# A change to a kernel

A Trainium2 kernel in Tile. Each change is traced through the code before it is run; then its result is given, and at the end why.

## The kernel

This version passes the check below.

~~~python
from collections import namedtuple
from contextlib import ExitStack
from math import ceil, sqrt
import concourse.bass as bass
import concourse.tile as tile
from concourse import mybir
from concourse._compat import with_exitstack
F32 = mybir.dt.float32
BF16 = mybir.dt.bfloat16
I32 = mybir.dt.int32
U8 = mybir.dt.uint8
AF = mybir.ActivationFunctionType
OP = mybir.AluOpType
AX = mybir.AxisListType
PSUM = bass.MemoryType.PSUM
DRAM = bass.MemoryType.DRAM
DVE = mybir.EngineType.DVE
ACT = mybir.EngineType.Activation
SP = mybir.EngineType.SP
Part = namedtuple("Part", "tensor others")
P = 128
D = 64
HE = 256
GE = 2 * HE
W = 42
DW = D + W
PIECES = 3
NB = 512
K = 4
AHEAD = 3
CHUNKS = 7
HEAD = 64
FIRST_ROWS = 8
FREE = 3
REST = 7
SPREADS = 5
LAGS = dict(xcopy=1, z=2, exps=3, softplus=4, layer2=5, message=6, sums=7, window=8)
BUFS = AHEAD + LAGS["window"] + 1
GATE = AHEAD + 2
FETCH = 3
PACE = "landing"
PAUSE = {}
COLUMNS = (8, 16)
BASES = 4
COLUMNS_FROM = 8
XH_PARTS = 4
CUTOFF = 5.0
EPS = 1e-5
LN2 = 0.6931471805599453
BIG = 30.0
def node_blocks(N):
    first = N % NB
    assert N > NB and first % 2 == 0 and first <= HE
    sizes = ([first] if first else []) + [NB] * (N // NB)
    return [(sum(sizes[:i]), n) for i, n in enumerate(sizes)]
def block_steps(N, NG):
    steps = []
    for at, n in node_blocks(N):
        share = sqrt(min(1.0, (at + n) / N))
        spread = sqrt(share * (1.0 - share) / (NG * GE))
        steps.append(ceil(NG * (share + SPREADS * spread)))
    return steps
def slots_by_columns(NG):
    slots, taken = [], set()
    for queue in (1, 0):
        columns, n = COLUMNS[queue], 0
        for g in range(NG - 2):
            if columns and (g - 1 - COLUMNS_FROM) * columns >= (n + 1) * P and not {g - 1, g, g + 1} & taken:
                slots.append((queue, g, queue + 1))
                taken.add(g)
                n += 1
    return sorted(slots)
def column_columns(NG):
    queues = [queue for queue, _, _ in slots_by_columns(NG)]
    return [-(-queues.count(queue) // columns) * columns if columns else 0 for queue, columns in enumerate(COLUMNS)]
def chunk_of(i, NCH):
    c = i - LAGS["z"] + CHUNKS
    return c if i >= LAGS["z"] and c < NCH else None
def nodes_ready(g, NCH):
    return min(NCH, CHUNKS * (1 + max(0, (g - FETCH - 1 - LAGS["z"]) // CHUNKS))) * P
@with_exitstack
def gnn_resnorm_kernel(ctx: ExitStack, tc: tile.TileContext, a: dict, out: bass.AP, E: int):
    nc = tc.nc
    x = a["x"]
    N = x.shape[0]
    NG = a["eT"].shape[1]
    NR = a["dst_h"].shape[1]
    NH = 2 * NG
    NCH = a["xT"].shape[1]
    NBL = -(-N // NB)
    WIDE = max(NBL * NB, N - 1 + W)
    assert NCH * P >= N - 1 + W and NR * P >= NH and 8 * D * N < 2**24
    half_n = a["xh"].shape[1]
    xh_at = nc.sbuf_base + -nc.sbuf_base % 32
    nc.alloc_sbuf_tensor("arena", [P, half_n], F32)
    xh = nc.alloc_sbuf_tensor_at("xh", [P, 4 * half_n], U8, offset=xh_at).ap()
    assert xh_at + 4 * half_n < 2**16
    const = ctx.enter_context(tc.tile_pool(name="const", bufs=1, side="right"))
    dram = ctx.enter_context(tc.tile_pool(name="dram", bufs=1, space=DRAM))
    inner = ctx.enter_context(ExitStack())
    loads = inner.enter_context(tc.tile_pool(name="loads", bufs=2, side="right"))
    work = inner.enter_context(tc.tile_pool(name="work", bufs=2, side="right"))
    psum = ctx.enter_context(tc.tile_pool(name="psum", bufs=2, space=PSUM))
    def z_tile():
        return psum.tile([P, 2, NB], F32, name="z")
    def gh_tile():
        return psum.tile([P, NB], F32, name="gh")
    def tx_tile():
        return psum.tile([P, NB], F32, name="tx")
    table = dram.tile([P * NCH, 2 * D], F32, name="table")
    src_i = const.tile([P, NG, K], I32, name="src_i")
    rel = const.tile([P, NG, K], F32, name="rel")
    cut = const.tile([P, NG, K], F32, name="cut")
    base_i = const.tile([33, NR * P], I32, name="base_i")
    far_i = const.tile([1, 1], I32, name="far_i")
    sums = const.tile([P, WIDE], F32, name="sums")
    sizes = {"ident": P, "least": NR, "most": NR, "wnb": 2 * D, "iota": K * W, "we1": 2 * D, "we2": 2 * D, "wn2": D,
             "ws1": 4 * D, "ws2": 2 * D, "bs1": 1}
    consts = const.tile([P, sum(sizes.values())], F32, name="consts")
    packed, at = {}, 0
    for name, n in sizes.items():
        packed[name] = consts[:, at : at + n]
        at += n
    FIRST = P + 2 * NR + 2 * D
    ident, least, most, wn2 = (packed[name] for name in ("ident", "least", "most", "wn2"))
    wnb = packed["wnb"][: D + 1, :]
    iota = packed["iota"].rearrange("p (k w) -> p k w", k=K)
    we1, we2, ws2 = (packed[name].rearrange("p (h d) -> p h d", h=2) for name in ("we1", "we2", "ws2"))
    ws1 = packed["ws1"].rearrange("p (q o d) -> p q o d", q=2, o=2)
    one = const.tile([P, 1], F32, name="one")
    half = const.tile([P, 1], F32, name="half")
    eps = const.tile([P, 1], F32, name="eps")
    ones3 = const.tile([PIECES, HE], BF16, name="ones3")
    be3 = const.tile([PIECES, 2, D], BF16, name="be3")
    row3 = const.tile([PIECES, 2, K, D], BF16, name="row3")
    rs3 = const.tile([PIECES, K, D], BF16, name="rs3")
    slots = slots_by_columns(NG)
    by_columns = {(g, k) for _, g, k in slots}
    columns_of = column_columns(NG)
    columns_at = const.tile([P, sum(columns_of)], I32, name="columns_at")
    pause = const.tile([P, max(PAUSE.values(), default=1)], F32, name="pause")
    wn1_twice = const.tile([P, 2 * D], F32, name="wn1_twice")
    wns = const.tile([DW, REST, 2, 2 * D], F32, name="wns")
    xgs, eTs = {}, {}
    made = {}
    def note(key, ins):
        made.setdefault(key, []).append(ins)
        return ins
    def behind(ins, *keys):
        for key in keys:
            for other in made.get(key, []):
                tc.add_manual_dep(ins.ins, other.ins.name,
                                  mybir.DependencyInfo(mybir.DependencyClass.Sync, mybir.DependencyReason.DATA),
                                  reason="one place of a step takes its waits")
    table_bytes = table.rearrange("(o n) d -> o (n d)", o=1).bitcast(U8)
    def padding(g, k):
        return g * GE + k % 2 * HE + k // 2 * P >= E
    def gather(g):
        xgs[g] = loads.tile([P, K, P], F32, name="xg", bufs=BUFS)
        xg, needs, n = xgs[g], [("transposes", g - GATE)], 0
        if PACE == "landing":
            needs.append(("last", g - 1))
        for k in range(K):
            if padding(g, k) or (g, k) in by_columns:
                nc.vector.memset(xg[:, k, :D], 0.0)
                continue
            ins = note(("gather", g), nc.gpsimd.indirect_dma_start(
                out=xg[:, k, :D], out_offset=None, in_=x,
                in_offset=bass.IndirectOffsetOnAxis(ap=src_i[:, g, k : k + 1], axis=0)))
            behind(ins, *needs)
            needs, n = [], n + 1
        made["last", g] = [ins]
        if PACE == "pause" and g > FREE:
            nc.gpsimd.memset(pause[:, : PAUSE[n]], 0.0)
    bases = {}
    def load(g):
        old = ("transposes", g - GATE)
        if g % 2 == 0:
            n = min(2, NG - g)
            both = loads.tile([P, 2, HE], F32, name="eT", bufs=4)
            behind(note(("load", g), nc.sync.dma_start(both[:, :n], a["eT"][:, g : g + n, :])), old)
            for j in range(n):
                eTs[g + j] = both[:, j]
            _, at = nc.values_load_multi_w_load_instructions(
                base_i[32:33, 2 * g : 2 * g + 4], engines=[SP], min_val=0, max_val=8 * D * (N - 1),
                skip_runtime_bounds_check_because="they were clamped to these bounds")
            bases[g], bases[g + 1] = at[:2], at[2:]
        for h in range(2):
            behind(note(("load", g), nc.sync.dma_start(
                wns[D:DW, g % REST, h, :].bitcast(U8),
                table_bytes[:, bass.ds(bases[g][h], 8 * D * W)].rearrange("o (w f) -> (o w) f", w=W))), old)
    engines = ((nc.vector, DVE), (nc.scalar, ACT))
    own = [[slot for slot in slots if slot[0] == queue] for queue in range(2)]
    column_tiles, side_tiles, chosen_columns = {}, {}, {}
    column_at, columns_done, whole, chosen_next = [[], []], [0, 0], [], []
    def columns_left(i, queue):
        return len(own[queue]) * P - columns_done[queue] if i >= COLUMNS_FROM else 0
    def read_columns(i, queue):
        if columns_left(i, queue) <= 0:
            return
        n, count = columns_done[queue], COLUMNS[queue]
        p, q = (n // count) % P, queue * columns_of[0] + n // (count * P) * count
        column_at[queue] = nc.values_load_multi_w_load_instructions(
            columns_at[p : p + 1, q : q + count], engines=[engines[queue][1]], min_val=xh_at,
            max_val=xh_at + 4 * (half_n - 1), skip_runtime_bounds_check_because="src holds rows of x")[1]
    def columns(i, queue, pool):
        count = min(COLUMNS[queue], columns_left(i, queue))
        for j in range(count):
            m, r = divmod(columns_done[queue] + j, P)
            slot = own[queue][m]
            if r == 0:
                column_tiles[slot] = pool.tile([P, P], F32, name=f"column{queue}", bufs=2)
                side_tiles[slot] = pool.tile([P, P], I32, name=f"side{queue}", bufs=2)
                at = slots.index(slot)
                nc.sync.dma_start(side_tiles[slot], a["sides"][at : at + 1, :].rearrange("o p -> (o p)")
                                  .partition_broadcast(P))
            copy = nc.vector.tensor_copy if queue == 0 else nc.scalar.copy
            copy(column_tiles[slot].bitcast(U8)[:, 4 * r : 4 * r + 4], xh[:, bass.ds(column_at[queue][j] - xh_at, 4)])
            if r == P - 1:
                whole.append(slot)
        columns_done[queue] += max(count, 0)
    def choose(pool):
        ready = list(chosen_next)
        chosen_next[:] = whole
        del whole[:]
        for slot in ready:
            queue, g, k = slot
            chosen_columns[g, k] = pool.tile([P, P], F32, name=f"chosen{queue}", bufs=2)
            for h, op in enumerate((OP.is_lt, OP.is_ge)):
                part = slice(h * D, (h + 1) * D)
                nc.vector.scalar_tensor_tensor(chosen_columns[g, k][part], side_tiles[slot][part], float(half_n),
                                               column_tiles[slot][part], op, OP.mult)
    xTs, zs, us, cs, ss, ghs, hs, msgs, scs = ({} for _ in range(9))
    def onehot(g):
        last = nc.vector.tensor_tensor(xgs[g][:, :, D:DW], iota, rel[:, g, :].to_broadcast([P, K, W]), OP.is_equal)
        note(("onehot", g), last)
    def transposes(g, *needs):
        tx = tx_tile()[:DW].rearrange("f (k e) -> f k e", k=K)
        for k in range(K):
            ins = nc.tensor.transpose(tx[:, k, :], xgs[g][:, k, :DW], ident)
            if k == 0:
                behind(ins, *needs)
        note(("transposes", g), ins)
        xTs[g] = tx
    def xcopy(g):
        xT = work.tile([DW, K, P], F32, name="xT")
        note(("xcopy", g), nc.scalar.copy(xT, xTs[g]))
        xTs[g] = xT.rearrange("f (t h) e -> f h t e", h=2)
    def layer1_bias(g, *needs):
        first = nc.tensor.matmul(zs[g][:, 0, :HE], be3.rearrange("q h d -> q (h d)"), ones3, start=True, stop=False,
                                 skip_group_check=True)
        behind(first, *needs)
    def layer1_edge(g):
        nc.tensor.matmul(zs[g][:, 0, :HE], we1.rearrange("a h d -> a (h d)"), eTs[g], start=False, stop=True,
                         skip_group_check=True)
    def layer1_node(g):
        for h in range(2):
            zn = zs[g][:, h, HE * (1 - h) : HE * (2 - h)]
            chosen = [t for t in range(2) if (g, 2 * t + h) in by_columns]
            nc.tensor.matmul(zn, wns[:, g % REST, h, :], xTs[g][:, h], start=True, stop=not chosen,
                             skip_group_check=True)
            for t in chosen:
                nc.tensor.matmul(zn[:, t * P : (t + 1) * P], wn1_twice, chosen_columns[g, 2 * t + h], start=False,
                                 stop=True, skip_group_check=True)
    def z_of(g):
        return zs[g].rearrange("p b e -> p (b e)")[:, : 3 * HE]
    def exps(g):
        us[g] = work.tile([P, 3 * HE], F32, name="u")
        nc.scalar.activation(us[g], z_of(g), AF.Exp)
    def logs(g):
        nc.scalar.activation(us[g], us[g], AF.Ln, bias=one)
    def zcopy(g):
        cs[g] = work.tile([P, 3 * HE], F32, name="c")
        nc.vector.tensor_copy(cs[g], z_of(g))
    def softplus(g):
        ss[g] = work.tile([P, 3, 2, P], F32, name="s")
        nc.vector.scalar_tensor_tensor(ss[g].rearrange("p i t e -> p (i t e)"), us[g], BIG, cs[g], OP.min, OP.max)
    def busy(z):
        nc.tensor.matmul(z, we1.rearrange("a h d -> a (h d)"), ident, start=True, stop=True, skip_group_check=True)
    def busy_before_node(g):
        busy(zs[g][:, 1, :P])
    def layer2_bias(g):
        gh = gh_tile()
        busy(gh[:, :P])
        nc.tensor.matmul(gh, ones3[:, :P], row3.rearrange("q i k d -> q (i k d)"), start=True, stop=False,
                         skip_group_check=True)
        ghs[g] = gh.rearrange("p (i k d) -> p i k d", i=2, k=K)
    def layer2_edge(g):
        v = ghs[g].rearrange("p i (t h) d -> p i t h d", t=2)
        for t in range(2):
            nc.tensor.matmul(v[:, 0, t], ss[g][:, 0, t, :], we2, start=False, stop=False, skip_group_check=True)
    def layer2_node(g):
        for h in range(2):
            for t in range(2):
                nc.tensor.matmul(ghs[g][:, 1, 2 * t + h, :], ss[g][:, 1 + h, t, :], wn2, start=False,
                                 stop=h == 1 and t == 1, skip_group_check=True)
    def layer2(g):
        layer2_edge(g)
        layer2_node(g)
    def hcut(g):
        hs[g] = work.tile([P, K, D], F32, name="h", bufs=1)
        nc.vector.tensor_mul(hs[g], ghs[g][:, 1], cut[:, g, :].to_broadcast([P, K, D]))
    def message(g):
        msgs[g] = work.tile([P, K, D], F32, name="msg")
        nc.vector.tensor_mul(msgs[g], ghs[g][:, 0], hs[g])
    def scatter(g, sc):
        for t in range(2):
            ins = nc.tensor.matmul(sc, msgs[g][:, 2 * t : 2 * t + 2, :].rearrange("p h f -> p (h f)"),
                                   xgs[g][:, 2 * t : 2 * t + 2, D:DW], start=t == 0, stop=t == 1, skip_group_check=True)
        note(("scatter", g), ins)
        scs[g] = sc
    window_at = {}
    def window_bases(g):
        g -= g % BASES
        _, at = nc.values_load_multi_w_load_instructions(
            base_i[0:1, 2 * g : 2 * (g + BASES)], engines=[DVE], min_val=0, max_val=N - 1,
            skip_runtime_bounds_check_because="they were clamped to these bounds")
        for j in range(BASES):
            window_at[g + j] = at[2 * j : 2 * j + 2]
    def window(g):
        if g not in window_at:
            window_bases(g)
        for h in range(2):
            part = sums[h * D : (h + 1) * D, bass.ds(window_at[g][h], W)]
            nc.vector.tensor_add(part, part, scs[g][h * D : (h + 1) * D, h * W : (h + 1) * W])
    def node_block(first, n, pool):
        nq = -(-n // HE)
        p = min(P, n // 2)
        t = {}
        rows = slice(first, first + n)
        def tile3(name):
            return pool.tile([P, 2, 2, D], F32, name=name, bufs=3)[:p, :nq]
        def small(name):
            return pool.tile([P, 2, 2], F32, name=name, bufs=2)[:p, :nq]
        def take():
            t["y"] = tile3("y")
            nc.sync.dma_start(t["y"], x[rows, :].rearrange("(q p k) d -> p q k d", q=nq, k=2))
            t["sums"] = pool.tile([P, 2, HE], F32, name="block", bufs=2)[:, :nq]
            nc.vector.tensor_copy(t["sums"], sums[:, first : first + nq * HE].rearrange("f (q e) -> f q e", q=nq))
            t["l"], t["zb"] = (pool.tile([P, HE], F32, name=name, bufs=2) for name in ("l_s", "zb"))
        def hidden(j):
            part = slice(j * P, (j + 1) * P)
            def tensor(z):
                t["z", j] = z
                for q in range(nq):
                    nc.tensor.matmul(z, ws1[:, q].rearrange("f o d -> f (o d)"), t["sums"][:, q, part], start=q == 0,
                                     stop=q == nq - 1, skip_group_check=True)
            def clamp():
                nc.vector.tensor_scalar(t["l"][:, part], t["z", j], packed["bs1"], BIG, OP.add, OP.min)
                nc.vector.tensor_scalar(t["zb"][:, part], t["z", j], packed["bs1"], None, OP.add)
            return Part(tensor, clamp)
        def center():
            mean = small("mean")
            nc.vector.tensor_reduce(mean, t["y"], AX.X, OP.add)
            nc.vector.scalar_tensor_tensor(t["y"], mean.to_broadcast([p, nq, 2, D]), -1.0 / D, t["y"], OP.mult, OP.add)
        def logs():
            nc.scalar.activation(t["l"], t["l"], AF.Exp)
            nc.scalar.activation(t["l"], t["l"], AF.Ln, bias=half, scale=0.5)
        def ssp():
            nc.vector.scalar_tensor_tensor(t["l"], t["zb"], -LN2, t["l"], OP.add, OP.max)
        def layer2(q):
            def tensor(z):
                slots = t["l"].rearrange("f (p k) -> f k p", k=2)
                t["u", q] = u = z[:p].rearrange("p (k d) -> p k d", k=2)
                nc.tensor.matmul(z[:p], ones3[:, :p], rs3.rearrange("q k d -> q (k d)")[:, : 2 * D], start=True,
                                 stop=False, skip_group_check=True)
                for k in range(2):
                    nc.tensor.matmul(u[:, k, :], slots[:, k, :p], ws2[:, q, :], start=False, stop=k == 1,
                                     skip_group_check=True)
            def add():
                y = t["y"][:, q]
                nc.vector.scalar_tensor_tensor(y, y, 2.0, t["u", q], OP.mult, OP.add)
            return Part(tensor, add)
        def square():
            t["y2"] = tile3("y2")
            nc.scalar.activation(t["y2"], t["y"], AF.Square)
        def variance():
            t["v"] = small("var")
            nc.vector.tensor_reduce(t["v"], t["y2"], AX.X, OP.add)
        def root():
            t["r"] = small("rstd")
            nc.scalar.activation(t["r"], t["v"], AF.Ln, bias=eps[:p], scale=1.0 / D)
            nc.scalar.activation(t["r"], t["r"], AF.Exp, scale=-0.5)
        def scale():
            v, r = small("scaled"), t["r"]
            nc.vector.tensor_scalar(v, t["v"], 1.0 / D, EPS, OP.mult, OP.add)
            nc.vector.tensor_mul(v, v, r)
            nc.vector.scalar_tensor_tensor(v, v, -0.5, r, OP.mult, OP.mult)
            nc.vector.scalar_tensor_tensor(r, v, 1.5, r, OP.add, OP.mult)
            nc.vector.tensor_mul(t["y"], t["y"], r.to_broadcast([p, nq, 2, D]))
        def store():
            nc.sync.dma_start(out[rows, :].rearrange("(q p k) d -> p q k d", q=nq, k=2), t["y"])
        return [(0, Part(None, take)), (1, hidden(0)), (1, hidden(1)), (1, Part(None, center)),
                (1, Part(None, logs)), (1, Part(None, ssp)), (1, layer2(0))] + [(1, layer2(q)) for q in range(1, nq)] + [
                (2, Part(None, square)), (1, Part(None, variance)), (1, Part(None, root)), (1, Part(None, scale)),
                (2, Part(None, store))]
    def node_part(part):
        if part.tensor:
            part.tensor(gh_tile()[:, :P])
        part.others()
    with tc.manual_schedule():
        cols = a["src_l"].rearrange("p (g k) -> p g k", k=K)
        prep = inner.enter_context(tc.tile_pool(name="prep", bufs=1, side="right"))
        assert NCH % CHUNKS == 0 and CHUNKS <= 2 * K and NCH * P <= WIDE and 2 * HEAD <= P
        xTcs = {}
        ends = WIDE - NR * HE
        assert ends - 2 * NR * P >= 2 * CHUNKS * P
        dst_h = sums[:, ends:].rearrange("p (r e) -> p r e", r=NR).bitcast(I32)
        spread = sums[:, ends - NR * P : ends].rearrange("p (r q) -> p r q", r=NR)
        base_b = sums[:, ends - 2 * NR * P : ends - NR * P]
        by_node = table.rearrange("(c p) f -> p c f", p=P)
        tbs, t = {}, {}
        def load_x(m):
            xTcs[m] = loads.tile([D + 1, CHUNKS, P], F32, name="xTc", bufs=2)
            nc.sync.dma_start(xTcs[m], a["xT"][:, m * CHUNKS : (m + 1) * CHUNKS, :])
        brow = prep.tile([1, 4, D], F32, name="brow")
        columns_i = prep.tile([P, sum(columns_of)], I32, name="columns_i")
        dist = cut.rearrange("p g k -> p (g k)")
        dst_i = rel.bitcast(I32)
        targets = a["dst_l"].rearrange("p (g k) -> p g k", k=K)
        nc.sync.dma_start(src_i[:, :FIRST_ROWS, :], cols[:, :FIRST_ROWS, :])
        nc.scalar.dma_start(dst_h, a["dst_h"])
        load_x(0)
        nc.scalar.dma_start(consts[:, :FIRST], a["consts"][:, :FIRST])
        nc.sync.dma_start(src_i[:, FIRST_ROWS:HEAD, :], cols[:, FIRST_ROWS:HEAD, :])
        nc.sync.dma_start(dst_i[:, :HEAD, :], targets[:, :HEAD, :])
        nc.scalar.dma_start(consts[:, FIRST:], a["consts"][:, FIRST:])
        nc.scalar.dma_start(brow.rearrange("o i d -> o (i d)"), a["biases"])
        nc.sync.dma_start(dist, a["dist_l"])
        nc.sync.dma_start(wns[:D].rearrange("f r h o -> f (r h) o"),
                          a["Wn1"][:D, :].rearrange("f (r o) -> f r o", r=1).to_broadcast([D, 2 * REST, 2 * D]))
        load_x(1)
        nc.vector.memset(one, 1.0)
        nc.vector.memset(half, 0.5)
        nc.vector.memset(eps, EPS)
        nc.vector.memset(ones3, 1.0)
        ones = prep.tile([P, P], F32, name="ones")
        nc.vector.memset(ones, 1.0)
        units = prep.tile([1, PIECES, PIECES], BF16, name="units")
        nc.vector.memset(units, 0.0)
        for q in range(PIECES):
            nc.vector.memset(units[:, q, q : q + 1], 1.0)
        nln2 = prep.tile([P, 1], F32, name="nln2")
        nc.vector.memset(nln2, -LN2)
        steep = prep.tile([P, 1], F32, name="steep")
        nc.vector.memset(steep, 5.0 * (CUTOFF - 1.5))
        def piece():
            return loads.tile([P, CHUNKS, 2 * D], F32, name="tb", bufs=2)
        def clear(first, last):
            nc.vector.memset(sums[:, first * P : WIDE if last == NCH else last * P], 0.0)
        tb = piece()
        ps = z_tile().rearrange("p b (k f) -> p (b k) f", k=K)
        for c in range(CHUNKS):
            nc.tensor.matmul(ps[:, c, :], xTcs[0][:, c, :], wnb, start=True, stop=True)
        nc.scalar.copy(tb, ps[:, :CHUNKS, :])
        nc.sync.dma_start(by_node[:, :CHUNKS], tb)
        low = prep.tile([P, NR], F32, name="low")
        def lowest(first, last):
            part = low[:, first:last]
            nc.vector.tensor_reduce(part, dst_h[:, first:last], AX.X, OP.min)
            nc.vector.tensor_scalar(part, part, 0.0, None, OP.max)
            nc.vector.tensor_tensor(part, part, most[:, first:last], OP.min)
            n = last - first
            nc.vector.tensor_tensor(spread[:, first:last],
                                    ident.rearrange("p (r q) -> p r q", r=1).to_broadcast([P, n, P]),
                                    part.to_broadcast([P, n, P]), OP.mult)
        def everywhere(first, last):
            for r in range(first, last, K):
                n = min(K, last - r)
                ps = gh_tile()[:, : n * P]
                nc.tensor.matmul(ps, ones, spread[:, r : r + n].rearrange("p r q -> p (r q)"), start=True, stop=True)
                nc.vector.tensor_copy(base_b[:, r * P : (r + n) * P], ps)
            part = slice(first * P, last * P)
            nc.vector.tensor_copy(base_i[:1, part], base_b[:1, part])
            nc.vector.tensor_scalar(base_i[32:33, part], base_b[32:33, part], float(8 * D), None, OP.mult)
        def relative(first, last):
            nc.vector.tensor_copy(rel[:, first:last], dst_i[:, first:last])
            for h in range(2):
                r = rel[:, first:last, 2 * h : 2 * h + 2]
                nc.vector.tensor_sub(r, r, base_b[:, 2 * first : 2 * last].rearrange("p (g h) -> p g h", h=2))
        lowest(0, 1)
        everywhere(0, 1)
        relative(0, HEAD)
        ps = gh_tile()
        for i, w in enumerate((we2[:D, 0, :], wn2)):
            n = w.shape[0]
            nc.tensor.matmul(ps[:1, i * D : (i + 1) * D], nln2[:n], w, start=True, stop=True)
        nc.vector.tensor_add(brow[:, 1:3, :], brow[:, 1:3, :], ps[:1, : 2 * D].rearrange("o (i d) -> o i d", d=D))
        mean = prep.tile([P, 3], F32, name="mean_w")
        nc.vector.tensor_reduce(mean[:, :2], ws2, AX.X, OP.add)
        nc.vector.tensor_reduce(mean[:1, 2:], brow[:, 3, :], AX.X, OP.add)
        nc.vector.scalar_tensor_tensor(ws2, mean[:, :2].to_broadcast([P, 2, D]), -1.0 / D, ws2, OP.mult, OP.add)
        nc.vector.scalar_tensor_tensor(brow[:, 3, :], mean[:1, 2:].to_broadcast([1, D]), -1.0 / D, brow[:, 3, :],
                                       OP.mult, OP.add)
        pieces = prep.tile([1, PIECES, 4 * D], BF16, name="pieces")
        flat = brow.rearrange("o i d -> o (i d)")
        for q in range(PIECES):
            nc.vector.tensor_copy(pieces[:, q, :], flat)
            if q < PIECES - 1:
                nc.vector.tensor_sub(flat, flat, pieces[:, q, :])
        ps = gh_tile()[:PIECES, : 4 * D]
        for q in range(PIECES):
            nc.tensor.matmul(ps, units[:, q, :], pieces[:, q, :], start=q == 0, stop=q == PIECES - 1)
        ps = ps.rearrange("q (i d) -> q i d", i=4)
        for k in range(2):
            nc.vector.tensor_copy(be3[:, k, :], ps[:, 0, :])
        for k in range(K):
            nc.vector.tensor_copy(row3[:, :, k, :], ps[:, 1:3, :])
            nc.vector.tensor_copy(rs3[:, k, :], ps[:, 3, :])
        nc.scalar.activation(dist, dist, AF.Sigmoid, bias=steep, scale=-5.0)
        nc.scalar.preload_act_table_set("natural_log_exp_and_others")
        def places():
            upper = prep.tile([P, sum(columns_of)], F32, name="upper")
            nc.vector.tensor_scalar(upper, columns_i, float(half_n), float(-half_n), OP.is_ge, OP.mult)
            nc.vector.tensor_tensor(columns_i, columns_i, upper, OP.add)
            nc.vector.tensor_scalar(columns_at, columns_i, 4.0, float(xh_at), OP.mult, OP.add)
        def rest_of_bases():
            lowest(1, NR)
        def highest():
            high = prep.tile([P, NR], F32, name="high")
            nc.vector.tensor_reduce(high, dst_h, AX.X, OP.max)
            nc.vector.tensor_sub(high, high, low)
            nc.vector.tensor_scalar(high, high, float(1 - W), None, OP.add)
            early = prep.tile([P, NR], F32, name="early")
            nc.vector.tensor_sub(early, least, low)
            nc.vector.tensor_max(high, high, early)
            span = t["span"] = prep.tile([P, 1], F32, name="span")
            nc.vector.tensor_reduce(span, high, AX.X, OP.max)
        def far():
            ps = gh_tile()
            nc.tensor.transpose(ps[:1, :P], t["span"], ident)
            most_far = prep.tile([1, 1], F32, name="far")
            nc.vector.tensor_reduce(most_far, ps[:1, :P], AX.X, OP.max)
            nc.vector.tensor_scalar(far_i, most_far, 0.0, None, OP.is_gt)
        def load_xh(i):
            part = slice(half_n * i // XH_PARTS, half_n * (i + 1) // XH_PARTS)
            nc.sync.dma_start(xh.bitcast(F32)[:, part], a["xh"][:, part])
        def load_wn1():
            for h in range(2):
                nc.sync.dma_start(wn1_twice[h * D : (h + 1) * D, :], a["Wn1"][:D, :])
        def chunk(c, z):
            if c % CHUNKS == 0:
                tbs[c // CHUNKS] = piece()
            nc.tensor.matmul(z, xTcs[c // CHUNKS][:, c % CHUNKS, :], wnb, start=True, stop=True, skip_group_check=True)
        def keep_chunk(c, z):
            nc.scalar.copy(tbs[c // CHUNKS][:, c % CHUNKS, :], z)
            if c % CHUNKS == CHUNKS - 1:
                nc.sync.dma_start(by_node[:, c + 1 - CHUNKS : c + 1], tbs[c // CHUNKS])
        beside = {0: [lambda: nc.sync.dma_start(src_i[:, HEAD:, :], cols[:, HEAD:, :])],
                  1: [lambda: nc.sync.dma_start(columns_i, a["columns"]), load_wn1, lambda: load_xh(0),
                      lambda: lowest(1, NR)],
                  2: [lambda: load_xh(1), lambda: everywhere(1, NR)],
                  3: [lambda: load_xh(2), highest], 4: [lambda: load_xh(3), places, far],
                  6: [lambda: nc.sync.dma_start(dst_i[:, HEAD:, :], targets[:, HEAD:, :])]}
        for m in range(2, NCH // CHUNKS):
            beside.setdefault(m * CHUNKS + LAGS["z"] - CHUNKS - CHUNKS + 2, []).append(lambda m=m: load_x(m))
        parts_of_rest = 4
        for n in range(parts_of_rest):
            first, last_one = (HEAD + (NG - HEAD) * j // parts_of_rest for j in (n, n + 1))
            beside.setdefault(18 + 2 * n, []).append(lambda first=first, last_one=last_one: relative(first, last_one))
        with tc.tile_pool(name="finish", bufs=1) as finish:
            blocks = [[first, n, step, None, 0] for (first, n), step in zip(node_blocks(N), block_steps(N, NG))]
            kept, others = None, []
            lag = LAGS
            def at(f, g, *more):
                if 0 <= g < NG:
                    f(g, *more)
            clear(0, CHUNKS)
            i = -AHEAD
            while i < NG or blocks or others:
                zt = z_tile()
                n = i - lag["z"]
                if 0 <= n < NG:
                    zs[n] = zt
                spare = zt[:, 1, HE + 2 * W : HE + 2 * W + P]
                at(load, i + FETCH)
                at(gather, i + AHEAD)
                at(layer1_bias, n, ("load", n))
                at(scatter, i - lag["sums"], zt[:, 1, HE : HE + 2 * W])
                at(layer2_bias, i - lag["layer2"])
                at(layer2, i - lag["layer2"])
                at(layer1_edge, n)
                c, after = chunk_of(i, NCH), []
                started = [block for block in blocks if i >= block[2] + lag["sums"]]
                if c is not None:
                    chunk(c, spare)
                free = c is None
                now = []
                for block in started:
                    if block[3] is None:
                        block[3], block[4] = node_block(block[0], block[1], finish), i
                    while block[3]:
                        gap, part = block[3][0]
                        if i < block[4] + gap or part.tensor and not free:
                            break
                        block[3].pop(0)
                        block[4] = i
                        if part.tensor:
                            part.tensor(spare)
                            after.append(part.others)
                            free = False
                        else:
                            now.append(part.others)
                blocks = [block for block in blocks if block[3] is None or block[3]]
                if free and 0 <= n < NG:
                    busy_before_node(n)
                at(layer1_node, n)
                at(transposes, i, ("gather", i), ("onehot", i))
                at(xcopy, i - lag["xcopy"])
                at(exps, i - lag["exps"])
                at(logs, i - lag["exps"])
                if kept:
                    keep_chunk(*kept)
                kept = None if c is None else (c, spare)
                at(softplus, i - lag["softplus"])
                at(hcut, i - lag["message"])
                at(message, i - lag["message"])
                at(zcopy, i - lag["exps"])
                at(onehot, i + 1)
                at(window, i - lag["window"])
                for action in others + now:
                    action()
                others = after
                if c is not None:
                    clear(c, c + 1)
                for queue in (1, 0):
                    if 0 <= i < NG:
                        read_columns(i, queue)
                        columns(i, queue, finish)
                if 0 <= i < NG:
                    choose(finish)
                for action in beside.get(i, []):
                    action()
                i += 1
    inner.close()
    far = nc.values_load(far_i[0:1, 0:1], min_val=0, max_val=1,
                         skip_runtime_bounds_check_because="a comparison's result")
    with tc.If(far > 0), tc.tile_pool(name="outside", bufs=1) as o:
        iota_n = o.tile([P, NB], F32, name="iota_n")
        nc.gpsimd.iota(iota_n, pattern=[[1, NB]], base=0, channel_multiplier=0,
                       allow_small_or_imprecise_dtypes=True)
        wn1 = o.tile([P, 2 * D], F32, name="wn1")
        nc.sync.dma_start(wn1, a["Wn1"])
        bnc = o.tile([P, 1], F32, name="bnc")
        nc.sync.dma_start(bnc, a["bn1"].rearrange("(f o) -> f o", o=1))
        with tc.For_i(0, NG, 1) as g:
            index = [o.tile([P, K], I32, name=f"index{i}") for i in range(2)]
            nc.vector.tensor_copy(index[0], src_i[:, bass.ds(g, 1), :].rearrange("p o k -> p (o k)"))
            nc.sync.dma_start(index[1], a["dst_l"][:, bass.ds(g * K, K)])
            away = o.tile([P, K], F32, name="away")
            nc.vector.tensor_scalar(away, rel[:, bass.ds(g, 1), :].rearrange("p o k -> p (o k)"), float(W), None,
                                    OP.is_ge)
            cutg = o.tile([P, K], F32, name="cutg")
            nc.vector.tensor_copy(cutg, cut[:, bass.ds(g, 1), :].rearrange("p o k -> p (o k)"))
            nc.vector.tensor_mul(away, away, cutg)
            to = o.tile([P, K], F32, name="to")
            nc.vector.tensor_copy(to, index[1])
            e = o.tile([P, HE], F32, name="e")
            nc.sync.dma_start(e, a["eT"][:, bass.ds(g, 1), :].rearrange("p o e -> p (o e)"))
            xg = o.tile([P, K, 2, D], F32, name="xg2")
            for k in range(K):
                for i in range(2):
                    nc.gpsimd.indirect_dma_start(
                        out=xg[:, k, i, :], out_offset=None, in_=x,
                        in_offset=bass.IndirectOffsetOnAxis(ap=index[i][:, k : k + 1], axis=0))
            z = z_tile()
            for k in range(K):
                nc.tensor.transpose(z[:, 0, k * P : (k + 1) * P], xg[:, k].rearrange("p i d -> p (i d)"), ident)
            xT = o.tile([P, NB], F32, name="xT2")
            nc.vector.tensor_copy(xT, z[:, 0, :])
            z = z_tile()
            nc.tensor.matmul(z[:, 1, :HE], be3.rearrange("q h d -> q (h d)"), ones3, start=True, stop=False,
                             skip_group_check=True)
            nc.tensor.matmul(z[:, 1, :HE], we1.rearrange("a h d -> a (h d)"), e, start=False, stop=True,
                             skip_group_check=True)
            nc.tensor.matmul(z[:, 0, :], wn1, xT, start=True, stop=True)
            zf = o.tile([P, 3 * HE], F32, name="zf")
            nc.vector.tensor_scalar(zf[:, :NB], z[:, 0, :], bnc, None, OP.add)
            nc.vector.tensor_copy(zf[:, NB:], z[:, 1, :HE])
            s = o.tile([P, 3 * HE], F32, name="s2")
            nc.scalar.activation(s, zf, AF.Exp)
            nc.scalar.activation(s, s, AF.Ln, bias=one)
            nc.vector.scalar_tensor_tensor(s, s, BIG, zf, OP.min, OP.max)
            gh = gh_tile()
            v = gh.rearrange("p (i k d) -> p i k d", i=2, k=K)
            nc.tensor.matmul(gh, ones3[:, :P], row3.rearrange("q i k d -> q (i k d)"), start=True, stop=False,
                             skip_group_check=True)
            for t in range(2):
                nc.tensor.matmul(v[:, 0, 2 * t : 2 * t + 2, :], s[:, NB + t * P : NB + (t + 1) * P], we2,
                                 start=False, stop=False, skip_group_check=True)
            for k in range(K):
                nc.tensor.matmul(v[:, 1, k, :], s[:, k * P : (k + 1) * P], wn2, start=False, stop=k == K - 1,
                                 skip_group_check=True)
            h = o.tile([P, K, D], F32, name="h2")
            nc.vector.tensor_mul(h, v[:, 1], away.to_broadcast([P, K, D]))
            msg = o.tile([P, K, D], F32, name="msg2")
            nc.vector.tensor_mul(msg, v[:, 0], h)
            for b in range(NBL):
                oh = o.tile([P, K, NB], F32, name="oh2")
                ps = gh_tile()
                for k in range(K):
                    nc.vector.tensor_scalar(oh[:, k, :], iota_n, to[:, k : k + 1], None, OP.is_equal)
                    nc.tensor.matmul(ps[:D], msg[:, k, :], oh[:, k, :], start=k == 0, stop=k == K - 1)
                part = sums[:D, b * NB : (b + 1) * NB]
                nc.vector.tensor_add(part, part, ps[:D])
                nc.vector.tensor_scalar(to, to, float(-NB), None, OP.add)
        for block in node_blocks(N):
            for _, part in node_block(*block, o):
                node_part(part)
def layouts(inputs):
    import numpy as np
    x = np.asarray(inputs["x"])
    src, dst = (np.asarray(inputs[n]) for n in ("src", "dst"))
    dist = np.asarray(inputs["edge_weight1"])[:, 0]
    edge = np.asarray(inputs["edge_attr_64"])
    N, E = x.shape[0], src.shape[0]
    NG = -(-E // GE)
    NR = -(-2 * NG // P)
    NCH = -(-(N - 1 + W) // P)
    def padded(v, n, fill):
        return np.concatenate([v, np.full((n - v.shape[0],) + v.shape[1:], fill, v.dtype)])
    def lanes(v, fill):
        v = padded(v, NG * GE, fill).reshape(NG, 2, 2, P)
        return np.ascontiguousarray(v.transpose(3, 0, 2, 1).reshape(P, NG * K))
    out = {"x": np.ascontiguousarray(x)}
    out["src_l"] = lanes(src, 0)
    src_slots = out["src_l"].reshape(P, NG, K)
    slots = slots_by_columns(NG)
    out["sides"] = np.ascontiguousarray(np.stack([src_slots[:, g, k] for _, g, k in slots]))
    parts = []
    for queue, (count, n) in enumerate(zip(COLUMNS, column_columns(NG))):
        if n:
            v = np.concatenate([src_slots[:, g, k] for q, g, k in slots if q == queue])
            parts.append(padded(v, P * n, 0).reshape(-1, P, count).transpose(1, 0, 2).reshape(P, n))
    out["columns"] = np.ascontiguousarray(np.concatenate(parts, axis=1))
    half_n = -(-N // 2)
    out["xh"] = np.ascontiguousarray(np.concatenate([x[:half_n].T, padded(x[half_n:], half_n, 0.0).T]))
    out["dst_l"] = lanes(dst, dst[-1])
    out["dist_l"] = lanes(dist, 1e6)
    out["dst_h"] = np.ascontiguousarray(padded(dst, NR * P * HE, dst[-1]).reshape(NR, P, HE).transpose(1, 0, 2))
    e = padded(edge, NG * GE, 0.0).reshape(NG, 2, HE, D)
    out["eT"] = np.ascontiguousarray(e.transpose(1, 3, 0, 2).reshape(2 * D, NG, HE))
    t = padded(x, NCH * P, 0.0).reshape(NCH, P, D).transpose(2, 0, 1)
    out["xT"] = np.ascontiguousarray(np.concatenate([t, np.ones_like(t[:1])]))
    steps = block_steps(N, NG)
    least = np.zeros(NR * P, np.float32)
    for (at, n), step in zip(node_blocks(N), steps):
        least[2 * step : 2 * NG] = at + n
    most = np.full(NR * P, N - 1, np.float32)
    for g in range(NG):
        if nodes_ready(g, NCH) < NCH * P:
            most[2 * g : 2 * g + 2] = min(N - 1, nodes_ready(g, NCH) - W)
    w = {n: np.asarray(inputs[f"L0_gnn_{n}"]) for n in ("We1", "We2", "Ws1", "Ws2", "Wn1", "Wn2")}
    b = {n: np.asarray(inputs[f"L0_gnn_{n}"]) for n in ("be1", "be2", "bn1", "bn2", "bs1", "bs2")}
    def twice(v):
        t = np.zeros((2, v.shape[0], 2, v.shape[1]), np.float32)
        t[0, :, 0], t[1, :, 1] = v, v
        return t.reshape(2 * v.shape[0], 2 * v.shape[1])
    lower = np.zeros((P, 2 * D), np.float32)
    lower[:D], lower[D] = w["Wn1"][D:], b["bn1"]
    sides = np.zeros((2, D, 2, 2, D), np.float32)
    sides[:, :, 0, 0], sides[:, :, 1, 1] = w["Ws1"], w["Ws1"]
    out["consts"] = np.concatenate([
        np.eye(P, dtype=np.float32), least.reshape(NR, P).T, most.reshape(NR, P).T, lower,
        np.tile(np.arange(W, dtype=np.float32), (P, K)), twice(w["We1"]), twice(w["We2"]), w["Wn2"],
        sides.reshape(P, 4 * D), twice(w["Ws2"]), np.tile(b["bs1"], 2)[:, None]], axis=1)
    out["biases"] = np.concatenate([b[n] for n in ("be1", "be2", "bn2", "bs2")])[None]
    out["Wn1"], out["bn1"] = np.ascontiguousarray(w["Wn1"]), b["bn1"]
    return out
def kernel(**inputs):
    import concourse.bacc as bacc
    from concourse.bass_utils import run_bass_kernel_spmd
    nc = bacc.Bacc("TRN2", target_bir_lowering=False, num_devices=1)
    arrays, args = {}, {}
    for name, v in layouts(inputs).items():
        arrays[f"in_{name}"] = v
        args[name] = nc.dram_tensor(f"in_{name}", v.shape, mybir.dt.from_np(v.dtype), kind="ExternalInput").ap()
    out = nc.dram_tensor("out", inputs["x"].shape, F32, kind="ExternalOutput").ap()
    with tile.TileContext(nc) as tc:
        gnn_resnorm_kernel(tc, args, out, inputs["src"].shape[0])
    r = run_bass_kernel_spmd(nc, [arrays], core_ids=[0])
    return r.results[0]["out"]
~~~

## The check

Each version is built for the chip and then run in the instruction-level simulator with its race detector on. The run must end, and the outputs must be finite and agree with the reference within bounds. A version can fail by a data race, a semaphore race, a deadlock, NaN or inf, wrong values, a read of memory that it has not written, or a refusal by the build. The simulator fills memory that was never written with NaN and refuses most reads of bytes that still belong to an earlier tile. Tile gives a tile its slot at its first write; tiles of one tag take their slots in the order in which the code first writes them, while other ready work may be reordered; a deadlock over slots is found when the kernel is built. The race detector takes semaphore waits and drains, with what follows from them, as order. Queue order serves between TensorE's matmuls and transposes, except in the row-tile case below; on another engine it does not order a compute instruction's write after an earlier compute instruction's read, whatever the distance. It also counts as data races, when nothing orders them, two engines on one PSUM bank and 32-partition quadrant, reads included; two matmuls from different row tiles of one tiling mode into one bank and quadrant; and two Pool instructions in which different Q7 cores both read or both write the same 16 partitions, the cores being counted from each operand's start partition. A wait on an engine's compute instruction covers its earlier compute instructions. Most reads of SBUF or PSUM bytes last written under another tensor's name are refused, padding included.

## Change 1, to the kernel above

~~~diff
--- before.py
+++ after.py
@@ -34,13 +34,13 @@
 FREE = 3
 REST = 7
 SPREADS = 5
-LAGS = dict(xcopy=1, z=2, exps=3, softplus=4, layer2=5, message=6, sums=7, window=8)
-BUFS = AHEAD + LAGS["window"] + 1
+LAGS = dict(xcopy=1, z=2, exps=3, softplus=4, layer2=5, message=6, sums=7, window=9)
+BUFS = AHEAD + LAGS["sums"] + 2
 GATE = AHEAD + 2
 FETCH = 3
 PACE = "landing"
 PAUSE = {}
-COLUMNS = (8, 16)
+COLUMNS = (16, 8)
 BASES = 4
 COLUMNS_FROM = 8
 XH_PARTS = 4
@@ -269,9 +269,25 @@
         nc.scalar.activation(us[g], z_of(g), AF.Exp)
     def logs(g):
         nc.scalar.activation(us[g], us[g], AF.Ln, bias=one)
-    def zcopy(g):
-        cs[g] = work.tile([P, 3 * HE], F32, name="c")
-        nc.vector.tensor_copy(cs[g], z_of(g))
+    def keep(z, n, summed, extra):
+        ends = (0, 3 * HE, 3 * HE + 2 * W, 3 * HE + 2 * W + P)
+        held = [n is not None, summed is not None, bool(extra)]
+        c, at = None, 0
+        while at < 3:
+            end = at
+            while end < 3 and held[end]:
+                end += 1
+            if end > at:
+                c = work.tile([P, ends[3]], F32, name="c") if c is None else c
+                nc.scalar.copy(c[:, ends[at] : ends[end]], z.rearrange("p b e -> p (b e)")[:, ends[at] : ends[end]])
+            at = end + 1
+        if c is None:
+            return
+        if n is not None:
+            cs[n] = c[:, : 3 * HE]
+        if summed is not None:
+            scs[summed] = c[:, 3 * HE : 3 * HE + 2 * W]
+        return c[:, 3 * HE + 2 * W :]
     def softplus(g):
         ss[g] = work.tile([P, 3, 2, P], F32, name="s")
         nc.vector.scalar_tensor_tensor(ss[g].rearrange("p i t e -> p (i t e)"), us[g], BIG, cs[g], OP.min, OP.max)
@@ -341,13 +357,12 @@
         def hidden(j):
             part = slice(j * P, (j + 1) * P)
             def tensor(z):
-                t["z", j] = z
                 for q in range(nq):
                     nc.tensor.matmul(z, ws1[:, q].rearrange("f o d -> f (o d)"), t["sums"][:, q, part], start=q == 0,
                                      stop=q == nq - 1, skip_group_check=True)
-            def clamp():
-                nc.vector.tensor_scalar(t["l"][:, part], t["z", j], packed["bs1"], BIG, OP.add, OP.min)
-                nc.vector.tensor_scalar(t["zb"][:, part], t["z", j], packed["bs1"], None, OP.add)
+            def clamp(z):
+                nc.vector.tensor_scalar(t["l"][:, part], z, packed["bs1"], BIG, OP.add, OP.min)
+                nc.vector.tensor_scalar(t["zb"][:, part], z, packed["bs1"], None, OP.add)
             return Part(tensor, clamp)
         def center():
             mean = small("mean")
@@ -361,15 +376,15 @@
         def layer2(q):
             def tensor(z):
                 slots = t["l"].rearrange("f (p k) -> f k p", k=2)
-                t["u", q] = u = z[:p].rearrange("p (k d) -> p k d", k=2)
-                nc.tensor.matmul(z[:p], ones3[:, :p], rs3.rearrange("q k d -> q (k d)")[:, : 2 * D], start=True,
+                u = z.rearrange("p (k d) -> p k d", k=2)
+                nc.tensor.matmul(z, ones3[:, :P], rs3.rearrange("q k d -> q (k d)")[:, : 2 * D], start=True,
                                  stop=False, skip_group_check=True)
                 for k in range(2):
-                    nc.tensor.matmul(u[:, k, :], slots[:, k, :p], ws2[:, q, :], start=False, stop=k == 1,
+                    nc.tensor.matmul(u[:, k, :], slots[:, k, :], ws2[:, q, :], start=False, stop=k == 1,
                                      skip_group_check=True)
-            def add():
+            def add(z):
                 y = t["y"][:, q]
-                nc.vector.scalar_tensor_tensor(y, y, 2.0, t["u", q], OP.mult, OP.add)
+                nc.vector.scalar_tensor_tensor(y, y, 2.0, z[:p].rearrange("p (k d) -> p k d", k=2), OP.mult, OP.add)
             return Part(tensor, add)
         def square():
             t["y2"] = tile3("y2")
@@ -391,13 +406,16 @@
         def store():
             nc.sync.dma_start(out[rows, :].rearrange("(q p k) d -> p q k d", q=nq, k=2), t["y"])
         return [(0, Part(None, take)), (1, hidden(0)), (1, hidden(1)), (1, Part(None, center)),
-                (1, Part(None, logs)), (1, Part(None, ssp)), (1, layer2(0))] + [(1, layer2(q)) for q in range(1, nq)] + [
-                (2, Part(None, square)), (1, Part(None, variance)), (1, Part(None, root)), (1, Part(None, scale)),
+                (2, Part(None, logs)), (1, Part(None, ssp)), (1, layer2(0))] + [(1, layer2(q)) for q in range(1, nq)] + [
+                (3, Part(None, square)), (1, Part(None, variance)), (1, Part(None, root)), (1, Part(None, scale)),
                 (2, Part(None, store))]
     def node_part(part):
         if part.tensor:
-            part.tensor(gh_tile()[:, :P])
-        part.others()
+            z = gh_tile()[:, :P]
+            part.tensor(z)
+            part.others(z)
+        else:
+            part.others()
     with tc.manual_schedule():
         cols = a["src_l"].rearrange("p (g k) -> p g k", k=K)
         prep = inner.enter_context(tc.tile_pool(name="prep", bufs=1, side="right"))
@@ -560,14 +578,14 @@
             beside.setdefault(18 + 2 * n, []).append(lambda first=first, last_one=last_one: relative(first, last_one))
         with tc.tile_pool(name="finish", bufs=1) as finish:
             blocks = [[first, n, step, None, 0] for (first, n), step in zip(node_blocks(N), block_steps(N, NG))]
-            kept, others = None, []
+            kept, chunked, kept_part, waiting = (None, None, None, None), None, None, None
             lag = LAGS
             def at(f, g, *more):
                 if 0 <= g < NG:
                     f(g, *more)
             clear(0, CHUNKS)
             i = -AHEAD
-            while i < NG or blocks or others:
+            while i <= NG + lag["window"] or blocks:
                 zt = z_tile()
                 n = i - lag["z"]
                 if 0 <= n < NG:
@@ -576,12 +594,13 @@
                 at(load, i + FETCH)
                 at(gather, i + AHEAD)
                 at(layer1_bias, n, ("load", n))
-                at(scatter, i - lag["sums"], zt[:, 1, HE : HE + 2 * W])
+                summed = i - lag["sums"]
+                at(scatter, summed, zt[:, 1, HE : HE + 2 * W])
                 at(layer2_bias, i - lag["layer2"])
                 at(layer2, i - lag["layer2"])
                 at(layer1_edge, n)
-                c, after = chunk_of(i, NCH), []
-                started = [block for block in blocks if i >= block[2] + lag["sums"]]
+                c, after = chunk_of(i, NCH), None
+                started = [block for block in blocks if i >= block[2] + lag["window"] - 1]
                 if c is not None:
                     chunk(c, spare)
                 free = c is None
@@ -597,8 +616,7 @@
                         block[4] = i
                         if part.tensor:
                             part.tensor(spare)
-                            after.append(part.others)
-                            free = False
+                            after, free = part.others, False
                         else:
                             now.append(part.others)
                 blocks = [block for block in blocks if block[3] is None or block[3]]
@@ -608,19 +626,23 @@
                 at(transposes, i, ("gather", i), ("onehot", i))
                 at(xcopy, i - lag["xcopy"])
                 at(exps, i - lag["exps"])
+                extra = keep(*kept)
                 at(logs, i - lag["exps"])
-                if kept:
-                    keep_chunk(*kept)
-                kept = None if c is None else (c, spare)
+                if chunked:
+                    keep_chunk(*chunked)
+                chunked = None if c is None else (c, spare)
+                kept = zt, n if 0 <= n < NG else None, summed if 0 <= summed < NG else None, after
                 at(softplus, i - lag["softplus"])
                 at(hcut, i - lag["message"])
                 at(message, i - lag["message"])
-                at(zcopy, i - lag["exps"])
                 at(onehot, i + 1)
                 at(window, i - lag["window"])
-                for action in others + now:
+                if waiting:
+                    waiting[0](waiting[1])
+                waiting = (kept_part, extra) if kept_part else None
+                kept_part = after
+                for action in now:
                     action()
-                others = after
                 if c is not None:
                     clear(c, c + 1)
                 for queue in (1, 0):
~~~

### Trace

1. The hunks in order.
- Constants: `window=9`; `BUFS = AHEAD + LAGS["sums"] + 2`; `COLUMNS = (16, 8)`.
- `zcopy` (VectorE) goes. `keep` (ScalarE) copies up to 980 fp32 columns of a z tile into tag `c`, and redirects `cs`, `scs` and the node parts to it.
- `hidden` and `layer2(q)`: the second half takes its source as an argument, and layer2's matmuls write all 128 partitions.
- Gaps: `logs` 1 to 2, `square` 2 to 3.
- `node_part` passes `z`.
- Loop: new end condition, `started` offset `window - 1`, and the states `kept, chunked, kept_part, waiting`.

2. `BUFS`. The old value is 3+8+1 = 12 and the new one is 3+7+2 = 12. The `xg` of group g is first written at step g-3 and last read by `scatter` at step g+7. Group g+12 claims the slot at step g+9. `window` does not read `xg`, so its longer lag does not matter here.

3. `COLUMNS`. Queue 0 (VectorE) now takes 16 per step, so slot n fills in steps 8+8n to 15+8n. `choose` delays one step, to 16+8n. `slots_by_columns` demands (g-9)*16 >= 128(n+1), so g >= 17+8n, and `layer1_node(g)` runs at step g+2 >= 19+8n. Queue 1 has 8 per step: full at 23+16n, chosen at 24+16n, g >= 25+16n, used at 27+16n. Queue 1 picks first (25, 41, ...), so queue 0's second slot moves from 25 to 27.
Is `bufs=2` enough? `chosen0` of slot n+2 is written at 32+8n, and slot n's last reader is near 21+8n. `column0` of n+2 starts at 24+8n, after the read at 16+8n. Both hold.
Layout: `column_columns` and `layouts` both reshape by `COLUMNS`, and `read_columns` uses `(n // count) % P` with the same count, so host and kernel agree.

4. Registers. VectorE now loads 16 column values beside the 8 of `window_bases`, where it had 8 and 8. ScalarE drops from 16 to 8. The column values are dead after their step. The Trainium skill does not say how many registers an engine has, so this stays a small open risk of a refusal.

5. `keep`, by hand. `ends = (0, 768, 852, 980)`.
- First trips: `n`, `summed` and `extra` are None, all `held` are False, the loop leaves with `c is None` and returns before `z` is used.
- Middle with all held: one copy 0:980.
- [T, F, T]: copies 0:768 and 852:980, with `at = end + 1` skipping the hole.
- [F, T, F]: copies 768:852.

Are the copied bytes written? Columns 0:256 come from the bias and edge matmuls, 256:512 and 512:768 from `layer1_node`, 768:852 from `scatter` over 128 partitions, and 852:980 from the node part. The last needs all 128 partitions: `hidden` writes 128, and layer2 formerly wrote only `z[:p]`. The new `ones3[:, :P]` and `slots[:, k, :]` fill all rows, so a short first block leaves no unwritten rows.

6. Do layer2's extra rows read written data? `t["l"]` is 256 wide; both `clamp` halves write it, from `t["sums"]` of nq*256 columns. For the first block nq = 1 and columns 0:256 lie inside `clear(0, CHUNKS)`. The values are finite, and only `z[:p]` is consumed.

7. Accumulation bits in bank 1. The order is `scatter` (start, stop), spare group (start to stop), optional `busy`, then the h=1 node matmuls. The PSUM page says `first_mm` clears bits of the bank's quadrants but not data. Each group ends before the next starts, and layer2's three matmuls stand together. Earlier sums survive as data.

8. Which z tile does `keep` read? At step i `kept` holds zt(i), n = i-2 and summed = i-7; `keep` runs at step i+1, where `exps` handles g = i-2, so `cs[n]` and `us[n]` match. zt(i+2) reclaims the slot after step i+1's ScalarE reads (`exps`, `keep`, `keep_chunk`). VectorE no longer touches z in the loop, so z meets only TensorE and ScalarE, which Tile orders by bank. ScalarE reading PSUM across two banks into fp32 SBUF is legal.

9. Slots of `c`, bufs 2. c(j) is written at step j. Its readers at step j+1 are: `softplus(j-3)`, with `cs[j-3]` set at step j; `window(j-8)`, with `scs` set at step j for summed = j-8; and `waiting`, for a part issued at j-1, kept at j, run at j+1. c(j+2) comes at step j+2, later in program order. The ScalarE write waits on VectorE work of the earlier step, and each dependency points back in program order, so these slots make no cycle.
`scs[g]` is first the PSUM slice from `scatter`, replaced at step g+8, before `window` at g+9.

10. Operand quadrants. `window` now has two SBUF inputs: `sums` from partition h*64 and `scs[g][h * D : ...]`, also from h*64. The VectorE page names differing start quadrants as the hang condition; these are equal. `clamp`, `add` and `softplus` all start at partition 0.

11. Block timing. `take` runs at i >= step+8, after `window(step-1)` at step+8 in the same trip, since `now` follows `window`. With take at s: hidden at s+1 and s+2, clamps at s+3 and s+4, `logs` at s+5, `ssp` at s+6, layer2 at s+7 and s+8, adds at s+9 and s+10, `square` at s+11. Each consumer follows its producer. `free` allows one tensor part per step, so a scalar `after` suffices.

12. Slots in `finish`. A block's store moves from s+14 to s+16 while `take` moves one later for every block. Could `y` (bufs 3), `block` or `l_s` (bufs 2) be asked for before release in program order? Block spacing depends on N and E, which are not printed. With spacing of a dozen or more steps the slots hold; blocks piled up behind chunk steps lose only a step or two of margin. A deadlock cannot be excluded, but nothing printed shows one.

13. End. `while i <= NG + 9 or blocks`: the last window is at NG+8, and `waiting` empties long before a block's store. `clear` precedes windows by more than before. In the `If`, `node_part` hands the PSUM `z` to `others(z)`, and plain parts get no argument.

14. Space. `c` grows by 212 floats, 1696 bytes over two buffers; the total cannot be formed.

15. Weighing. No certain fault appears. The remaining risks are a block-slot deadlock (step 12) and the VectorE registers (step 4). The riskiest new access is `window`'s read of `scs[g]` in `c`, closed by `scs[summed] = c[...]` at step g+8 with two buffers. The forecast is a pass.

Verdict before the run: it passes the check (chance of passing: 80 in 100).

### Result

The version passed the check.

## Why change 1 passed

A near version read memory that it had not written, or went out of bounds:

~~~text
RuntimeError: Attempt to read data for psum tensor z_13413 (id: 298) accessed memory that's potentially conflicting with
  - z_12567 (line 105, id: 280)
~~~

From that version to this one:

~~~diff
--- before.py
+++ after.py
@@ -271,9 +271,17 @@
         nc.scalar.activation(us[g], us[g], AF.Ln, bias=one)
     def keep(z, n, summed, extra):
-        first, end = 0 if n is not None else 3 * HE, 3 * HE + (2 * W if summed is not None else 0) + (P if extra else 0)
-        if first == end:
+        ends = (0, 3 * HE, 3 * HE + 2 * W, 3 * HE + 2 * W + P)
+        held = [n is not None, summed is not None, bool(extra)]
+        c, at = None, 0
+        while at < 3:
+            end = at
+            while end < 3 and held[end]:
+                end += 1
+            if end > at:
+                c = work.tile([P, ends[3]], F32, name="c") if c is None else c
+                nc.scalar.copy(c[:, ends[at] : ends[end]], z.rearrange("p b e -> p (b e)")[:, ends[at] : ends[end]])
+            at = end + 1
+        if c is None:
             return
-        c = work.tile([P, 3 * HE + 2 * W + P], F32, name="c")
-        nc.scalar.copy(c[:, first:end], z.rearrange("p b e -> p (b e)")[:, first:end])
         if n is not None:
             cs[n] = c[:, : 3 * HE]
@@ -369,9 +377,9 @@
             def tensor(z):
                 slots = t["l"].rearrange("f (p k) -> f k p", k=2)
-                u = z[:p].rearrange("p (k d) -> p k d", k=2)
-                nc.tensor.matmul(z[:p], ones3[:, :p], rs3.rearrange("q k d -> q (k d)")[:, : 2 * D], start=True,
+                u = z.rearrange("p (k d) -> p k d", k=2)
+                nc.tensor.matmul(z, ones3[:, :P], rs3.rearrange("q k d -> q (k d)")[:, : 2 * D], start=True,
                                  stop=False, skip_group_check=True)
                 for k in range(2):
-                    nc.tensor.matmul(u[:, k, :], slots[:, k, :p], ws2[:, q, :], start=False, stop=k == 1,
+                    nc.tensor.matmul(u[:, k, :], slots[:, k, :], ws2[:, q, :], start=False, stop=k == 1,
                                      skip_group_check=True)
             def add(z):
~~~

The easiest place to break is `keep`, which copies one z tile whose three column ranges are filled by different producers: 0:768 by layer 1, 768:852 by `scatter`, 852:980 by a node part. At some steps a producer is absent. The last block has share 1, so its step is NG. `take` falls no earlier than NG+8 and `hidden` no earlier than NG+9, where `n` and `summed` are both out of range. The new loop then sees [F, F, T]. It skips both holes with `at = end + 1` and copies exactly 852:980.

The near version computed one run: first = 768 and end = 768 + 0 + 128 = 896. That reads 84 columns which this tile never wrote, and misses 84 columns of the part. Its other differing lines wrote only `z[:p]`, so a block with p below 128 left rows unwritten under a 128-row copy. `ones3[:, :P]` and `slots[:, k, :]` now fill them.

The message, a read of `z_13413` meeting bytes of `z_12567`, fits the row gap. It names no instruction; the tail read follows from the code for any N, while the row gap needs a short first block. The deciding rule, refusal of bytes last written under another tensor's name, comes from the stated check and the message.

On a chip. No chip run of this version is shown, and a pass in the simulator leaves that open.

The trace in hindsight. Step 5 decided it: it matched every copied column range with its writer and saw that all 128 rows are needed, which covers both gaps of the near version. It worked [T, F, T] by hand, while the tail case is [F, F, T]; the same line closes that one. The pass settles, for the tested sizes, the register doubt of step 4, the block-slot deadlock doubt of step 12 and the space total that step 14 could not form. Steps 4, 12 and 14 rested on limits or sizes not printed.

To carry over. When separate reads of a PSUM tile are merged into one copy, list the producers present at the first, middle and drain steps, and check that every column and every partition copied was written by this tile.
